# A change to a kernel

A Trainium2 kernel in raw Bass. Each change is traced through the code before it is run; then its result is given, and at the end why.

## The inputs

From the reference program:

~~~python
kernel_name = 'mk_adj_resnorm_d2_adj_r2_8bcbf5'
~~~

The reference program's inputs, by name, type and shape:

~~~text
x: float32 [512, 128]
adj: int32 [512, 512]
L0_gnn_edge_table: float32 [262144, 128]
L0_gnn_w_ih: float32 [384, 128]
L0_gnn_w_hh: float32 [384, 128]
L0_gnn_b_ih: float32 [384]
L0_gnn_b_hh: float32 [384]
L1_gnn_W: float32 [4, 128, 32]
L1_gnn_a: float32 [4, 64, 1]
~~~

## The kernel

This version passes the check below. Parts that the changes do not touch are left out, as marked.

~~~python
from contextlib import ExitStack
import concourse.bass as bass
from concourse import mybir
F32 = mybir.dt.float32
F16 = mybir.dt.float16
BF16 = mybir.dt.bfloat16
U32 = mybir.dt.uint32
I32 = mybir.dt.int32
ALU = mybir.AluOpType
ACT = mybir.ActivationFunctionType
P = 128
EPS = 1e-5
# ... lines 13 to 16 left out
def build_gnn(nc, x, adj, edge_table, w_ih, w_hh, b_ih, b_hh, w_gat, a_gat, out):
    N, H = x.shape
    Q = N // P
    NH, _, D = w_gat.shape
    G = 4
# ... lines 22 to 27 stand in the diff
    NGROUP = N // G
    assert H == P and NH * D == H and Q == 4
    with ExitStack() as ctx:
        def sb(name, shape, dt=F32):
            return ctx.enter_context(nc.sbuf_tensor(name, shape, dt))
        def ps(name, shape, dt=F32):
            return ctx.enter_context(nc.psum_tensor(name, shape, dt))
        def sem(name):
            return ctx.enter_context(nc.semaphore(name))
        x_sb = sb("x_sb", [P, Q, H])
        x_il = sb("x_il", [P, Q, H])
        adj_i = sb("adj_i", [P, Q, N], I32)
# ... lines 40 to 60 stand in the diff
        vals = sparse_area[:, 0:NC * (H + NH)].rearrange("p (c f) -> p c f", c=NC)
        zmax_f = sparse_area[0:NH, NC * (H + NH):NC * (H + NH) + S]
        zmax = sparse_area[0:NH, NC * (H + NH) + S:NC * (H + NH) + 2 * S]
# ... lines 64 to 66 left out
        iota_s = sb("iota_s", [P, S], F16)
        node_id = sb("node_id", [P, Q])
        slot_half = sb("slot_half", [P, NC])
# ... lines 70 to 76 stand in the diff
        xres = y
        ones_adj = sb("ones_adj", [P, N], F16)
        prefix = sb("prefix", [P, Q, N], F16)
# ... lines 80 to 91 left out
        colhot = sb("colhot", [P, Q, S], F16)
        rowhotT = sb("rowhotT", [P, NC, N])
        sgn = sb("sgn", [P, 2, N], F16)
        cnt = sb("cnt", [P, NC])
        row1 = sb("row1", [P, NC])
        row0 = sb("row0", [P, NC])
# ... lines 98 to 103 stand in the diff
        jrow = sb("jrow", [P, S], F16)
        rrow = sb("rrow", [NH, S + 2])
        newrow = sb("newrow", [NH, S + 1])
        edge = sb("edge", [P, NC, H])
        xg = sb("xg", [P, NC, H])
        eprod = sb("eprod", [P, NC, H])
# ... lines 110 to 115 left out
        z_sb = sb("z_sb", [P, NC, NH])
        z2 = sb("z2", [P, NC, NH])
        p_edge = sb("p_edge", [P, NC, NH])
        dinv = sb("dinv", [P, Q, NH])
        g_r = sb("g_r", [P, Q, H])
# ... lines 121 to 126 stand in the diff
        mhalf = sb("mhalf", [P, Q])
        rstd = sb("rstd", [P, Q])
# ... lines 129 to 135 stand in the diff
        m1 = sb("m1", [P, NH])
        nmax = sb("nmax", [P, NH])
        e_sb = T_buf[:].rearrange("p b g f -> p (b g f)")[:, NH * N:2 * NH * N].rearrange("p (n j) -> p n j", n=NH)
        p_sb = prod[:].rearrange("p b g f -> p (b g f)")[:, 0:NH * N].rearrange("p (n j) -> p n j", n=NH)
# ... lines 140 to 146 stand in the diff
        ps_t = [ps(f"ps_t{k}", [P, 4, P]) for k in range(2)]
# ... lines 148 to 162 stand in the diff
        s_const = sem("s_const"); s_biasrow = sem("s_biasrow"); s_abd = sem("s_abd")
        s_wide = sem("s_wide"); s_wa = sem("s_wa"); s_wacp = sem("s_wacp")
        s_adjf = sem("s_adjf"); s_neg = sem("s_neg")
        s_tp = sem("s_tp"); s_tc = sem("s_tc")
        s_prod = sem("s_prod"); s_acol = sem("s_acol"); s_agg = sem("s_agg"); s_aggc = sem("s_aggc")
        s_gate = sem("s_gate"); s_rz = sem("s_rz"); s_dv = sem("s_dv"); s_nn = sem("s_nn"); s_npre = sem("s_npre")
# ... lines 169 to 175 stand in the diff
        s_rr = sem("s_rr"); s_rrc = sem("s_rrc"); s_xg = sem("s_xg"); s_xgc = sem("s_xgc")
        s_edge = [sem(f"s_edge{c}") for c in range(NC)]
        s_ep = sem("s_ep"); s_rT = sem("s_rT"); s_aggs = sem("s_aggs"); s_aggT = sem("s_aggT")
        s_emp = sem("s_emp"); s_er = sem("s_er"); s_erc = sem("s_erc"); s_new = sem("s_new")
        s_uv3 = sem("s_uv3"); s_z = sem("s_z"); s_zs = sem("s_zs"); s_zT = sem("s_zT"); s_zm = sem("s_zm"); s_mT = sem("s_mT")
        s_hg = sem("s_hg"); s_mean = sem("s_mean"); s_meanc = sem("s_meanc"); s_ze = sem("s_ze"); s_pe = sem("s_pe")
        s_vals = sem("s_vals"); s_num = sem("s_num"); s_ds = sem("s_ds"); s_dd = sem("s_dd"); s_pl = sem("s_pl")
        s_o = sem("s_o"); s_out = sem("s_out")
        x_v = x.rearrange("(p q) h -> p q h", q=Q)
# ... lines 185 to 188 left out
        def batch(b):
            return slice(b * BS, (b + 1) * BS)
        @block.sync
# ... lines 192 to 199 stand in the diff
                for b in range(NBUF):
                    sp.dma_start(T_buf[:, b], T_v[b * G:(b + 1) * G].rearrange("i p f -> p i f")).then_inc(s_T[b], 16)
                with sp.Fori(0, NGROUP // NBUF - 1) as it:
                    for b in range(NBUF):
                        sp.wait_ge(s_prod, it * NBUF + b + 1)
                        src = T_v[bass.ds((it * NBUF + b + NBUF) * G, G)].rearrange("i p f -> p i f")
                        sp.dma_start(T_buf[:, b], src).then_inc(s_T[b], 16)
            sp.wait_ge(s_o, 1)
            sp.dma_start(out_v, out_sb[:]).then_inc(s_out, 16)
            sp.wait_ge(s_out, 16)
        @block.gpsimd
        def _(pool):
            nc.gpsimd.memset(ident[:], 0.0).then_inc(s_const, 1)
            nc.gpsimd.memset(headmask[:], 1.0).then_inc(s_const, 1)
            nc.gpsimd.memset(upper16[:], 0.0).then_inc(s_const, 1)
            nc.gpsimd.iota(iota_s[:], [[1, S]], base=0, channel_multiplier=0,
                           allow_small_or_imprecise_dtypes=True).then_inc(s_iota, 1)
            nc.gpsimd.iota(node_id[:], [[1, Q]], base=0, channel_multiplier=Q,
                           allow_small_or_imprecise_dtypes=True).then_inc(s_iota, 1)
            nc.gpsimd.iota(slot_id[:], [[P, NC]], base=0, channel_multiplier=1,
                           allow_small_or_imprecise_dtypes=True).then_inc(s_iota, 1)
            pool.wait_ge(s_const, 3)
            nc.gpsimd.affine_select(out=ident[:], in_=ident[:], compare_op=ALU.not_equal, fill=1.0, base=0,
                                    pattern=[[-1, P]], channel_multiplier=1).then_inc(s_const, 1)
            nc.gpsimd.affine_select(out=headmask[:], in_=headmask[:], compare_op=ALU.is_ge, fill=0.0, base=0,
                                    pattern=[[-D, NH]], channel_multiplier=1).then_inc(s_const, 1)
            nc.gpsimd.affine_select(out=upper16[:], in_=upper16[:], compare_op=ALU.is_ge, fill=1.0, base=0,
                                    pattern=[[-1, P]], channel_multiplier=1).then_inc(s_const, 1)
            pool.wait_ge(s_const, 6)
            nc.gpsimd.affine_select(out=headmask[:], in_=headmask[:], compare_op=ALU.is_ge, fill=0.0, base=D - 1,
                                    pattern=[[D, NH]], channel_multiplier=-1).then_inc(s_const, 1)
            pool.wait_ge(s_xi, 16)
            nc.gpsimd.tensor_copy(x3[:, 0], x_il[:]).then_inc(s_x3, 1)
            pool.wait_ge(s_x3, 1)
            nc.gpsimd.tensor_tensor(xres[:], x_il[:], x3[:, 0], ALU.subtract).then_inc(s_x3, 1)
            pool.wait_ge(s_x3, 2)
            nc.gpsimd.tensor_copy(x3[:, 1], xres[:]).then_inc(s_x3, 1)
            pool.wait_ge(s_x3, 3)
            nc.gpsimd.tensor_tensor(x3[:, 2], xres[:], x3[:, 1], ALU.subtract).then_inc(s_x3, 1)
            for b in range(NB):
                pool.wait_ge(s_idx, b + 1)
                for c in range(b * B, (b + 1) * B):
# ... lines 242 to 251 stand in the diff
                pool.wait_ge(s_adjT, Q)
                with pool.Fori(0, NGROUP // 2) as it:
                    for par in range(2):
                        pool.wait_ge(s_agg, it * 2)
                        src = adjT[:].rearrange("p j (q i) -> p j q i", q=Q)[:, :, :, bass.ds(it * 2 + par, 1)]
                        nc.gpsimd.tensor_copy(acol[:, par].unsqueeze(3), src).then_inc(s_acol, 1)
            for k in range(2):
                pool.wait_ge(s_var, k + 1)
# ... lines 260 to 287 stand in the diff
                    act.wait_ge(s_sel, c + 1)
                    nc.scalar.activation(sgn[:, c % 2, 0:N - 1], sel_bank[c % 2][:, 0:N - 1], ACT.Sign, scale=-1.0,
                                         bias=slot_half[:, c:c + 1], accum_out=cnt[:, c:c + 1])
                    nc.scalar.copy(row1[:, c:c + 1], sel_bank[c % 2][:, N - 1:N]).then_inc(s_cnt, 1)
# ... lines 292 to 312 stand in the diff
            nc.scalar.copy(aggT[:].rearrange("h t p -> h (t p)"), agg_bank).then_inc(s_aggT, 1)
            sparse = act.value_load(flag[0:1, 0:1], min_val=0, max_val=1)
            with act.If(sparse == 0):
                for j in range(Q):
                    act.wait_ge(s_adjTp, j + 1)
                    nc.scalar.copy(adjT[:, j], ps_t[j % 2][:].rearrange("p q i -> p (q i)")).then_inc(s_adjT, 1)
                with act.Fori(0, NGROUP // 2) as it:
                    for par in range(2):
                        act.wait_ge(s_agg, it * 2 + par + 1)
                        dst = aggT[:].rearrange("h t p -> h (t p)")[:, bass.ds((it * 2 + par) * G, G)]
                        nc.scalar.copy(dst, ps_ab[par][:, 0:G]).then_inc(s_aggc, 1)
            act.wait_ge(s_gate, 1)
            nc.scalar.activation(g_r[:], ps_gate[0][:], ACT.Tanh, scale=0.5).then_inc(s_rz, 1)
            nc.scalar.activation(g_z[:], ps_gate[1][:], ACT.Tanh, scale=0.5).then_inc(s_rz, 1)
            act.wait_ge(s_npre, 1)
# ... lines 328 to 385 stand in the diff
                for c in range(b * B, (b + 1) * B):
                    if c >= 2:
                        pe.wait_ge(s_cnt, c - 1)
                    for q in range(Q):
                        mm = nc.tensor.matmul(sel_bank[c % 2], rowhot[:, q, c * P:(c + 1) * P], pos[:, q],
                                              start=(q == 0), stop=(q == Q - 1))
# ... lines 392 to 420 stand in the diff
            def aggregate(b):
                for c in range(b * B, (b + 1) * B):
                    pe.wait_ge(s_rT, c + 1)
                    pe.wait_ge(s_ep, c + 1)
                    mm = nc.tensor.matmul(agg_bank, eprod[:, c], rowhotT[:, c], start=(c == 0), stop=(c == NC - 1))
# ... lines 426 to 453 stand in the diff
                pe.wait_ge(s_aggT, 1)
                for j in range(Q):
                    if j >= 2:
                        pe.wait_ge(s_adjT, j - 1)
# ... lines 458 to 460 left out
                    mm.then_inc(s_adjTp, 1)
# ... lines 462 to 473 left out
            for k in range(3):
                for q in range(Q):
                    mm = nc.tensor.matmul(ps_gate[k][:, q], aggT[:, q], wT[:, k], start=False, stop=(q == Q - 1))
            mm.then_inc(s_gate, 1)
            pe.wait_ge(s_x1, 1)
            for q in range(Q):
                mm = nc.tensor.transpose(ps_t[0][:, q], x1[:, q], ident[:])
# ... lines 481 to 491 stand in the diff
                for n in range(NH):
# ... lines 493 to 499 stand in the diff
                        if n >= 2:
                            pe.wait_ge(s_ptc, t * NH + n - 1)
                        for j in range(Q):
                            mm = nc.tensor.transpose(ps_t[n % 2][:, j], p_sb[:, n, j * P:(j + 1) * P], ident[:])
# ... lines 504 to 509 left out
            with pe.Else():
                pe.wait_ge(s_uv3, 1)
                for b in range(NB):
                    for c in range(b * B, (b + 1) * B):
# ... lines 514 to 517 left out
                                             start=(q == 0), stop=False)
                        for q in range(Q):
                            mm = nc.tensor.matmul(at, colhot[:, q, c * P:(c + 1) * P],
# ... lines 521 to 530 stand in the diff
                        mm = nc.tensor.transpose(zT_bank[b][0:NH, (c - b * B) * P:(c - b * B + 1) * P], z2[:, c], ident[:])
                    mm.then_inc(s_zT, 1)
# ... lines 533 to 550 stand in the diff
                    pe.wait_ge(s_vals, c // B + 1)
                    for q in range(Q):
                        nc.tensor.matmul(num_bank[q // 2][:, q % 2], rowhotT[:, c].rearrange("s (p q) -> s q p", q=Q)[:, q],
# ... lines 554 to 559 left out
        def _(dve):
            chain = [0]
            def link(ins):
                chain[0] += 1
                ins.then_inc(s_dv, 1)
                dve.wait_ge(s_dv, chain[0])
            nc.vector.memset(ones_adj[:], 1.0).then_inc(s_c16, 1)
            nc.vector.memset(ones16[:], 1.0).then_inc(s_c16, 1)
            nc.vector.memset(ones_f[:], 1.0).then_inc(s_c16, 1)
# ... lines 569 to 573 left out
            nc.vector.memset(rrow[:, 0:1], -1.0)
            nc.vector.memset(rrow[:, S + 1:S + 2], -1.0)
            dve.wait_ge(s_bias, 32)
            for k in range(2):
                nc.vector.tensor_tensor(bias_row[:, k], bias_in[:, 0, k:k + 1].broadcast_to([1, Q, H]),
# ... lines 579 to 591 stand in the diff
                t = nc.vector.tensor_tensor_scan(prefix[:, q], ones_adj[:], adj_i[:, q], 0.0, ALU.mult, ALU.add)
            link(t)
            link(nc.vector.tensor_copy(deg16, prefix[:, :, N - 1]))
            nc.vector.tensor_reduce(sums[:, 1:2], deg16, AX, ALU.add).then_inc(s_sum, 1)
# ... lines 596 to 598 left out
            nc.vector.tensor_copy(base[:], ps_b[:, 0:Q]).then_inc(s_basec, 1)
            dve.wait_ge(s_basec, 1)
            def row_onehot(b):
                for q in range(Q):
                    nc.vector.tensor_scalar(is_ge[:, q], iota_s[:, batch(b)], base[:, q:q + 1], None, ALU.is_ge)
                    t = nc.vector.tensor_scalar(is_lt[:, q], iota_s[:, batch(b)], cum[:, q:q + 1], None, ALU.is_lt)
# ... lines 605 to 610 stand in the diff
            nc.vector.tensor_scalar(pos[:, :, N - 1], node_id[:], 1.0, None, ALU.add).then_inc(s_pos, 1)
            def edge_index(b):
                cs = slice(b * B, (b + 1) * B)
                dve.wait_ge(s_cnt, (b + 1) * B)
                link(nc.vector.tensor_scalar(rowoff[:, cs], row1[:, cs], float(N), (N - 1) / 2 - N, ALU.mult, ALU.add))
# ... lines 616 to 621 stand in the diff
                link(nc.vector.tensor_scalar(row0[:, cs], row1[:, cs], -1.0, None, ALU.add))
            def col_onehot(b):
                dve.wait_ge(s_jrc, b + 1)
                for q in range(Q):
                    t = nc.vector.tensor_scalar(colhot[:, q, batch(b)], jrow[:, batch(b)], node_id[:, q:q + 1], None,
                                                ALU.is_equal)
                t.then_inc(s_col, 1)
            def row_onehot_T(b):
                for c in range(b * B, (b + 1) * B):
# ... lines 631 to 668 stand in the diff
                dve.wait_ge(s_xi, 16)
                with dve.Fori(0, NGROUP // NBUF) as it:
                    for b in range(NBUF):
                        dve.wait_ge(s_T[b], it * 16 + 16)
                        dve.wait_ge(s_agg, it * NBUF)
                        xb = x_il[:].rearrange("p q h -> p (q h)").unsqueeze(1).broadcast_to([P, G, Q * H])
                        nc.vector.tensor_tensor(prod[:, b % 2], T_buf[:, b], xb, ALU.mult).then_inc(s_prod, 1)
            dve.wait_ge(s_rz, 1)
# ... lines 677 to 687 stand in the diff
                link(t)
                for q in range(Q):
                    t = nc.vector.bn_aggr(mv[:, q], st6[:, q])
                link(t)
                nc.vector.tensor_scalar(epsv[:], mv[:, :, 1], EPS, None, ALU.add).then_inc(s_var, 1)
                dve.wait_ge(s_rstd, k)
                for q in range(Q):
                    t = nc.vector.tensor_scalar(dst[:, q], src[:, q], mv[:, q, 0:1], rstd[:, q:q + 1],
                                                ALU.subtract, ALU.mult)
# ... lines 697 to 703 stand in the diff
                with dve.Fori(0, Q) as t:
                    at = [0]
                    per = 5 + NH
# ... lines 707 to 711 left out
                    for n in range(NH):
                        ins = nc.vector.tensor_tensor(vm[:, n], ps_v[n][:].rearrange("p q h -> p (q h)"),
# ... lines 714 to 724 left out
                    for n in range(NH):
                        dve.wait_ge(s_pt, t * NH + n + 1)
                        nc.vector.tensor_copy(pT[:, n], ps_t[n % 2][:]).then_inc(s_ptc, 1)
                    dve.wait_ge(s_p, t * NH + NH)
                    nc.vector.reciprocal(rinv[:], rsum[:]).then_inc(s_ri, 1)
                    dve.wait_ge(s_ri, t + 1)
# ... lines 731 to 734 left out
            with dve.Else():
# ... lines 736 to 738 left out
                    ins.then_inc(s_ds, 1)
                    dve.wait_ge(s_ds, steps[0])
                slink(nc.vector.tensor_copy(uv3[:, :, :, 0], u_sb[:]))
# ... lines 742 to 747 stand in the diff
                nc.vector.scalar_tensor_tensor(z2[:], z_sb[:], SLOPE, z_sb[:], ALU.mult, ALU.max).then_inc(s_zs, 1)
                for b in range(NB):
                    dve.wait_ge(s_zT, b + 1)
                    first = 0.0 if b == 0 else zmax_f[:, b * BS - 1:b * BS]
                    slink(nc.vector.tensor_tensor_scan(zmax_f[:, batch(b)], newrow[:, batch(b)], zT_bank[b][0:NH, 0:BS],
                                                       first, ALU.add, ALU.max))
                nc.vector.tensor_tensor_scan(zmax[:, ::-1], newrow[:, S:0:-1], zmax_f[:, ::-1],
                                             0.0, ALU.add, ALU.max).then_inc(s_zm, 1)
                dve.wait_ge(s_mT, 1)
                nc.vector.tensor_tensor(z_sb[:], z2[:], z_bank[:, 0:NC * NH].rearrange("p (c n) -> p c n", c=NC),
                                        ALU.subtract).then_inc(s_ze, 1)
                dve.wait_ge(s_pe, 1)
                for b in range(NB):
                    cs = slice(b * B, (b + 1) * B)
# ... lines 762 to 797 left out
~~~

## The check

Each version is built for the chip and then run in the instruction-level simulator with its race detector on. The run must end, and the outputs must be finite and agree with the reference within bounds. A version can fail by a data race, a semaphore race, a deadlock, NaN or inf, wrong values, a read of memory that it has not written, or a refusal by the build. The simulator fills memory that was never written with NaN and refuses most reads of bytes that still belong to an earlier tile. The race detector takes semaphore waits and drains, with what follows from them, as order. Queue order serves between TensorE's matmuls and transposes, except in the row-tile case below; on another engine it does not order a compute instruction's write after an earlier compute instruction's read, whatever the distance. It also counts as data races, when nothing orders them, two engines on one PSUM bank and 32-partition quadrant, reads included; two matmuls from different row tiles of one tiling mode into one bank and quadrant; and two Pool instructions in which different Q7 cores both read or both write the same 16 partitions, the cores being counted from each operand's start partition. A wait on an engine's compute instruction covers its earlier compute instructions. Most reads of SBUF or PSUM bytes last written under another tensor's name are refused, padding included.

## Change 1, to the kernel above

~~~diff
--- before.py
+++ after.py
@@ -22,6 +22,7 @@
     NBUF = 2
     NC = 9
     B = 3
+    BPE = 1
     NB = NC // B
     S = NC * P
     BS = B * P
@@ -40,21 +41,21 @@
         wih_sb = sb("wih_sb", [P, 3, H])
         whh_sb = sb("whh_sb", [P, 3, H])
         bias_in = sb("bias_in", [1, 2, 3, H])
-        wg_sb = sb("wg_sb", [P, NH, D])
+        wcat = sb("wcat", [P, H + 2 * NH])
         a_col = sb("a_col", [P, 2])
         ident = sb("ident", [P, P])
         ones_row = sb("ones_row", [1, P])
         bias_row = sb("bias_row", [1, 4, Q, H])
         headmask = sb("headmask", [P, NH])
-        colhot32 = sb("colhot32", [P, Q, S])
-        dense_area = colhot32[:].rearrange("p q s -> p (q s)")
-        adj_f = dense_area[:, 0:Q * N].rearrange("p (q j) -> p q j", q=Q)
-        negm = dense_area[:, Q * N:2 * Q * N].rearrange("p (q j) -> p q j", q=Q)
+        adj_f_all = sb("adj_f", [P, Q, N])
+        adj_f = adj_f_all[:]
+        negm_all = sb("negm", [P, Q, N])
+        negm = negm_all[:]
         adjT = sb("adjT", [P, Q, N])
         xT = sb("xT", [P, Q, P])
         wT = sb("wT", [P, 7, P])
         a_bd = sb("a_bd", [P, 2, NH])
-        wa = sb("wa", [P, 2 * NH])
+        wa = wcat[:, H:H + 2 * NH]
         wa_wide = sb("wa_wide", [P, NH, P])
         T_buf = sb("T_buf", [P, NBUF, G, Q * H])
         sparse_area = T_buf[:].rearrange("p b g f -> p (b g f)")
@@ -70,7 +71,7 @@
         upper16 = sb("upper16", [P, P], F16)
         ones16 = sb("ones16", [P, P], F16)
         ident16 = sb("ident16", [P, P], F16)
-        mean_col = sb("mean_col", [P, 1])
+        mean_col = sb("mean_col", [P, 1], BF16)
         ones_f = sb("ones_f", [P, P])
         x3 = sb("x3", [P, 3, Q, H], BF16)
         y = sb("y", [P, Q, H])
@@ -98,6 +99,8 @@
         slot_id = sb("slot_id", [P, NC])
         rowoff = sb("rowoff", [P, NC])
         eidx_f = sb("eidx_f", [P, NC])
+        sidx_f = sb("sidx_f", [P, NC])
+        sidx = sb("sidx", [P, NC], U32)
         eidx = sb("eidx", [P, NC], U32)
         jcast = sb("jcast", [P, NC, P], F16)
         rcast = sb("rcast", [P, NC, NH], F16)
@@ -121,6 +124,7 @@
         g_z = sb("g_z", [P, Q, H])
         g_n = sb("g_n", [P, Q, H])
         g_t = sb("g_t", [P, Q, H])
+        g_t2 = sb("g_t2", [P, Q, H])
         st6 = sb("st6", [P, Q, 6])
         mv = sb("mv", [P, Q, 2])
         epsv = sb("epsv", [P, Q])
@@ -129,7 +133,9 @@
         x1 = sb("x1", [P, Q, H])
         x1T = sb("x1T", [P, Q, P])
         x1T_il = x1T[:].rearrange("h t p -> h (t p)").rearrange("h (s q) -> h q s", q=Q)
-        h_sb = sb("h_sb", [P, Q, H])
+        h3 = sb("h3", [P, 3, Q, H], BF16)
+        hres = y
+        h_sb = g_t
         u_sb = sb("u_sb", [P, Q, 2 * NH])
         vm = T_buf[:].rearrange("p b g f -> p (b g f)")[:, 0:NH * N].rearrange("p (n j) -> p n j", n=NH)
         vmax = sb("vmax", [P, NH])
@@ -140,7 +146,7 @@
         rsum = sb("rsum", [P, NH])
         rinv = sb("rinv", [P, NH])
         pT = prod[:].rearrange("p b g f -> p (b g f)")[:, NH * N:2 * NH * N].rearrange("p (n q i) -> p n q i", n=NH, q=Q)
-        hp = sb("hp", [P, Q, H])
+        hp = g_t2
         out_sb = g_n
         ps_gate = [ps(f"ps_gate{k}", [P, Q, H]) for k in range(4)]
         ps_v = ps_gate
@@ -148,15 +154,19 @@
         ps_a = ps("ps_a", [P, Q, P])
         ps_b = ps("ps_b", [P, 512])
         sel_bank = [ps_t[k][:].rearrange("p q i -> p (q i)") for k in range(2)]
-        xg_bank = [ps_a[:].rearrange("p q i -> p (q i)"), ps_gate[3][:].rearrange("p q h -> p (q h)")]
+        xg_bank = ps_a[:].rearrange("p q i -> p (q i)")
+        rrow_bank = sel_bank
+        proj_bank = [t.rearrange("p q f -> p (q f)")[:, 0:2 * (H + 2 * NH)].rearrange("p (q f) -> p q f", q=2)
+                     for t in (ps_a[:], ps_gate[1][:])]
         agg_bank = ps_b[:]
         z_bank = ps_gate[0][:].rearrange("p q h -> p (q h)")
         zT_bank = [ps_t[0][:].rearrange("p q i -> p (q i)"), ps_t[1][:].rearrange("p q i -> p (q i)"),
+                   ps_b[:]]
+        hg_bank = [ps_gate[2][:].rearrange("p q h -> p (q h)"), ps_gate[3][:].rearrange("p q h -> p (q h)"),
                    ps_gate[1][:].rearrange("p q h -> p (q h)")]
-        hg_bank = [ps_gate[2][:].rearrange("p q h -> p (q h)"), ps_gate[3][:].rearrange("p q h -> p (q h)"), ps_b[:]]
         num_bank = [ps_t[k][:].rearrange("p q i -> p (q i)")[:, 0:2 * (H + NH)].rearrange("p (q f) -> p q f", q=2)
                     for k in range(2)]
-        row_bank = ps_gate[2][:].rearrange("p q h -> p (q h)")
+        row_bank = ps_gate[3][:].rearrange("p q h -> p (q h)")
         ps_ab = [ps_a[:].rearrange("p q i -> p (q i)"), ps_b[:]]
         s_x = sem("s_x"); s_xi = sem("s_xi"); s_adj = [sem(f"s_adj{q}") for q in range(Q)]; s_w = sem("s_w"); s_bias = sem("s_bias"); s_ac = sem("s_ac")
         s_T = [sem(f"s_T{b}") for b in range(NBUF)]
@@ -169,7 +179,7 @@
         s_var = sem("s_var"); s_rstd = sem("s_rstd"); s_x1 = sem("s_x1")
         s_h = sem("s_h"); s_hc = sem("s_hc"); s_v = sem("s_v")
         s_e = sem("s_e"); s_p = sem("s_p"); s_pt = sem("s_pt"); s_ptc = sem("s_ptc"); s_att = sem("s_att")
-        s_slot = sem("s_slot"); s_hnc = sem("s_hnc"); s_basec = sem("s_basec"); s_adjTp = sem("s_adjTp"); s_adjT = sem("s_adjT"); s_x1T = sem("s_x1T"); s_uc = sem("s_uc"); s_ri = sem("s_ri"); s_iota = sem("s_iota"); s_c16 = sem("s_c16"); s_x3 = sem("s_x3"); s_scan = sem("s_scan"); s_sq = sem("s_sq")
+        s_slot = sem("s_slot"); s_whh = sem("s_whh"); s_sidx = sem("s_sidx"); s_xs = [sem(f"s_xs{c}") for c in range(NC)]; s_h3 = sem("s_h3"); s_hres = sem("s_hres"); s_hnc = sem("s_hnc"); s_basec = sem("s_basec"); s_adjTp = sem("s_adjTp"); s_adjT = sem("s_adjT"); s_x1T = sem("s_x1T"); s_uc = sem("s_uc"); s_ri = sem("s_ri"); s_iota = sem("s_iota"); s_c16 = sem("s_c16"); s_x3 = sem("s_x3"); s_scan = sem("s_scan"); s_sq = sem("s_sq")
         s_sum = sem("s_sum"); s_base = sem("s_base"); s_tot = sem("s_tot"); s_flag = sem("s_flag"); s_pos = sem("s_pos")
         s_hn = sem("s_hn"); s_row = sem("s_row"); s_sel = sem("s_sel"); s_cnt = sem("s_cnt"); s_idx = sem("s_idx")
         s_cast = sem("s_cast"); s_jr = sem("s_jr"); s_jrc = sem("s_jrc"); s_col = sem("s_col"); s_c32 = sem("s_c32")
@@ -192,8 +202,9 @@
         def _(sp):
             for q in range(Q):
                 sp.dma_start(adj_i[:, q], adj_v[:, q]).then_inc(s_adj[q], 16)
+            sp.dma_start(whh_sb[:], w_hh.rearrange("(g p) h -> p g h", p=P)).then_inc(s_whh, 16)
             sp.dma_start(wih_sb[:], w_ih.rearrange("(g p) h -> p g h", p=P)).then_inc(s_w, 16)
-            sp.dma_start(whh_sb[:], w_hh.rearrange("(g p) h -> p g h", p=P)).then_inc(s_w, 16)
+            sp.dma_start(x_il[:], x_v).then_inc(s_xi, 16)
             sp.wait_ge(s_flag, 1)
             sparse = sp.value_load(flag[0:1, 0:1], min_val=0, max_val=1)
             with sp.If(sparse == 0):
@@ -242,10 +253,12 @@
                     nc.gpsimd.indirect_dma_start(
                         out=edge[:, c], out_offset=None, in_=edge_table,
                         in_offset=bass.IndirectOffsetOnAxis(ap=eidx[:, c:c + 1], axis=0)).then_inc(s_edge[c], 16)
-            pool.wait_ge(s_col, NB)
-            for q in range(Q):
-                t = nc.gpsimd.tensor_copy(colhot32[:, q], colhot[:, q])
-            t.then_inc(s_c32, 1)
+                if b >= BPE:
+                    pool.wait_ge(s_sidx, b - BPE + 1)
+                    for c in range(b * B, (b + 1) * B):
+                        nc.gpsimd.indirect_dma_start(
+                            out=xg[:, c], out_offset=None, in_=x,
+                            in_offset=bass.IndirectOffsetOnAxis(ap=sidx[:, c:c + 1], axis=0)).then_inc(s_xs[c], 16)
             pool.wait_ge(s_flag, 1)
             sparse = pool.value_load(flag[0:1, 0:1], min_val=0, max_val=1)
             with pool.If(sparse == 0):
@@ -260,28 +273,28 @@
                 nc.gpsimd.tensor_tensor(rstd[:], epsv[:], mhalf[:], ALU.pow).then_inc(s_rstd, 1)
         @block.scalar
         def _(act):
-            act.dma_start(x_sb[:], x.rearrange("(t p) h -> p t h", p=P)).then_inc(s_x, 16)
-            act.dma_start(x_il[:], x_v).then_inc(s_xi, 16)
-            act.dma_start(wg_sb[:], w_gat.rearrange("n p d -> p n d")).then_inc(s_w, 16)
             act.dma_start(bias_in[:, 0], b_ih.rearrange("(a g h) -> a g h", a=1, g=3)).then_inc(s_bias, 16)
             act.dma_start(bias_in[:, 1], b_hh.rearrange("(a g h) -> a g h", a=1, g=3)).then_inc(s_bias, 16)
+            act.dma_start(x_sb[:], x.rearrange("(t p) h -> p t h", p=P)).then_inc(s_x, 16)
+            act.dma_start(wcat[:, 0:H].rearrange("p (n d) -> p n d", n=NH), w_gat.rearrange("n p d -> p n d"))\
+                .then_inc(s_w, 16)
             with nc.allow_non_contiguous_dma(reason="256 attention weights"):
                 for n in range(NH):
                     act.dma_start(a_col[n * D:(n + 1) * D, :],
                                   a_gat[n, :, 0].rearrange("(k d) -> d k", k=2)).then_inc(s_ac, 16)
             act.wait_ge(s_tp, 1)
             nc.scalar.copy(xT[:], ps_t[0][:]).then_inc(s_tc, 1)
-            act.wait_ge(s_tp, 2)
-            nc.scalar.copy(wT[:, 0:4], ps_t[1][:]).then_inc(s_tc, 1)
-            act.wait_ge(s_tp, 3)
-            nc.scalar.copy(wT[:, 4:7], ps_t[0][:, 0:3]).then_inc(s_tc, 1)
-            act.wait_ge(s_wa, 1)
-            nc.scalar.copy(wa[:], ps_b[:, 0:2 * NH]).then_inc(s_wacp, 1)
             for q in range(Q):
                 act.wait_ge(s_adj[q], 16)
             nc.scalar.activation(rowhotT[:, 0:Q], adj_i[:], ACT.Square, accum_out=sums[:, 0:1]).then_inc(s_sq, 1)
+            act.wait_ge(s_tp, 2)
+            nc.scalar.copy(wT[:, 4:7], ps_t[1][:, 0:3]).then_inc(s_tc, 1)
+            act.wait_ge(s_tp, 3)
+            nc.scalar.copy(wT[:, 0:4], ps_a[:]).then_inc(s_tc, 1)
             act.wait_ge(s_hn, 1)
             nc.scalar.copy(hn_sb[:], ps_gate[3][:]).then_inc(s_hnc, 1)
+            act.wait_ge(s_wa, 1)
+            nc.scalar.copy(wa, ps_b[:, 0:2 * NH]).then_inc(s_wacp, 1)
             act.wait_ge(s_slot, 1)
             def count(b):
                 for c in range(b * B, (b + 1) * B):
@@ -292,21 +305,21 @@
             def keep_jrow(b):
                 act.wait_ge(s_jr, b + 1)
                 nc.scalar.copy(jrow[:, batch(b)], row_bank[:, 0:BS]).then_inc(s_jrc, 1)
-            def keep_xg_rrow(b):
+            def keep_xg(b):
                 act.wait_ge(s_xg, b + 1)
-                nc.scalar.copy(xg[:, b * B:(b + 1) * B].rearrange("p c h -> p (c h)"), xg_bank[b % 2][:, 0:BS])\
+                nc.scalar.copy(xg[:, b * B:(b + 1) * B].rearrange("p c h -> p (c h)"), xg_bank[:, 0:BS])\
                     .then_inc(s_xgc, 1)
-                act.wait_ge(s_rr, b + 1)
-                nc.scalar.copy(rrow[:, 1 + b * BS:1 + (b + 1) * BS], row_bank[0:NH, 0:BS]).then_inc(s_rrc, 1)
             count(0)
             count(1)
             keep_jrow(0)
             count(2)
-            keep_xg_rrow(0)
+            for b in range(BPE):
+                keep_xg(b)
             keep_jrow(1)
-            keep_xg_rrow(1)
             keep_jrow(2)
-            keep_xg_rrow(2)
+            for b in range(NB):
+                act.wait_ge(s_rr, b + 1)
+                nc.scalar.copy(rrow[:, 1 + b * BS:1 + (b + 1) * BS], rrow_bank[b % 2][0:NH, 0:BS]).then_inc(s_rrc, 1)
             act.wait_ge(s_er, 1)
             nc.scalar.copy(erow[:].rearrange("a q p -> a (q p)"), row_bank[0:1, :]).then_inc(s_erc, 1)
             act.wait_ge(s_aggs, 1)
@@ -328,58 +341,63 @@
             nc.scalar.activation(g_n[:], g_n[:], ACT.Tanh).then_inc(s_nn, 1)
             act.wait_ge(s_h, 1)
             nc.scalar.copy(x1T[:], ps_t[0][:]).then_inc(s_x1T, 1)
-            act.wait_ge(s_h, 3)
-            nc.scalar.copy(h_sb[:], ps_a[:]).then_inc(s_hc, 1)
+            act.wait_ge(s_uc, 1)
             with act.If(sparse == 0):
+                for k in range(2):
+                    t = nc.scalar.copy(h_sb[:, 2 * k:2 * k + 2], proj_bank[k][:, :, 0:H])
+                t.then_inc(s_hc, 1)
                 with act.Fori(0, Q) as t:
                     for n in range(NH):
                         act.wait_ge(s_e, t * NH + n + 1)
                         nc.scalar.activation(p_sb[:, n], e_sb[:, n], ACT.Exp, bias=nmax[:, n:n + 1],
                                              accum_out=rsum[:, n:n + 1]).then_inc(s_p, 1)
             with act.Else():
+                for k in range(2):
+                    t = nc.scalar.copy(h3[:, 0, 2 * k:2 * k + 2], proj_bank[k][:, :, 0:H])
+                t.then_inc(s_h3, 1)
+                act.wait_ge(s_hres, 1)
+                nc.scalar.copy(h3[:, 1], hres[:]).then_inc(s_h3, 1)
                 act.wait_ge(s_mean, 1)
                 nc.scalar.copy(meanrow[:, 0:H], ps_a[0:1, 0].rearrange("a i -> a i")).then_inc(s_meanc, 1)
                 act.wait_ge(s_ze, 1)
                 nc.scalar.activation(p_edge[:], z_sb[:], ACT.Exp).then_inc(s_pe, 1)
         @block.tensor
         def _(pe):
+            pe.wait_ge(s_biasrow, 1)
+            for k in range(4):
+                nc.tensor.matmul(ps_gate[k][:], ones_row[:], bias_row[:, k].rearrange("a q h -> a (q h)"),
+                                 start=True, stop=False)
             pe.wait_ge(s_const, 4)
             pe.wait_ge(s_x, 16)
             for q in range(Q):
                 mm = nc.tensor.transpose(ps_t[0][:, q], x_sb[:, q], ident[:])
             mm.then_inc(s_tp, 1)
-            pe.wait_ge(s_w, 48)
-            for g in range(3):
-                nc.tensor.transpose(ps_t[1][:, g], wih_sb[:, g], ident[:])
-            nc.tensor.transpose(ps_t[1][:, 3], wg_sb[:].rearrange("p n d -> p (n d)"), ident[:]).then_inc(s_tp, 1)
-            pe.wait_ge(s_tc, 1)
-            for g in range(3):
-                mm = nc.tensor.transpose(ps_t[0][:, g], whh_sb[:, g], ident[:])
-            mm.then_inc(s_tp, 1)
-            pe.wait_ge(s_tc, 3)
-            pe.wait_ge(s_abd, 1)
-            nc.tensor.matmul(ps_b[:, 0:2 * NH], wT[:, 3], a_bd[:].rearrange("p k n -> p (k n)"),
-                             start=True, stop=True).then_inc(s_wa, 1)
-            def bias(k):
-                nc.tensor.matmul(ps_gate[k][:], ones_row[:], bias_row[:, k].rearrange("a q h -> a (q h)"),
-                                 start=True, stop=False)
-            pe.wait_ge(s_biasrow, 1)
-            for k, g in ((3, 2), (0, 0), (1, 1)):
-                bias(k)
-                for q in range(Q):
-                    mm = nc.tensor.matmul(ps_gate[k][:, q], xT[:, q], wT[:, 4 + g], start=False,
-                                          stop=(k == 3 and q == Q - 1))
-                if k == 3:
-                    mm.then_inc(s_hn, 1)
-            pe.wait_ge(s_wacp, 1)
+            pe.wait_ge(s_const, 6)
+            pe.wait_ge(s_c16, 3)
             pe.wait_ge(s_sum, 1)
             for n in range(Q):
                 mm = nc.tensor.matmul(ps_b[:, 0:Q], upper16[:] if n == 0 else ones16[:], deg_pad[:, Q - n:2 * Q - n],
                                       start=(n == 0), stop=(n == Q - 1))
             mm.then_inc(s_base, 1)
+            pe.wait_ge(s_whh, 16)
+            for g in range(3):
+                mm = nc.tensor.transpose(ps_t[1][:, g], whh_sb[:, g], ident[:])
+            mm.then_inc(s_tp, 1)
+            pe.wait_ge(s_w, 32)
+            for g in range(3):
+                nc.tensor.transpose(ps_a[:, g], wih_sb[:, g], ident[:])
+            nc.tensor.transpose(ps_a[:, 3], wcat[:, 0:H], ident[:]).then_inc(s_tp, 1)
             pe.wait_ge(s_sq, 1)
             pe.wait_ge(s_basec, 1)
             nc.tensor.matmul(ps_b[:, 0:2], ones_f[:], sums[:], start=True, stop=True).then_inc(s_tot, 1)
+            def hidden(k, g):
+                for q in range(Q):
+                    mm = nc.tensor.matmul(ps_gate[k][:, q], xT[:, q], wT[:, 4 + g], start=False,
+                                          stop=(k == 3 and q == Q - 1))
+                return mm
+            pe.wait_ge(s_tc, 2)
+            hidden(3, 2).then_inc(s_hn, 1)
+            hidden(0, 0)
             def select(b):
                 pe.wait_ge(s_row, b + 1)
                 pe.wait_ge(s_pos, 1)
@@ -392,29 +410,30 @@
                     mm.then_inc(s_sel, 1)
             def source_row(b):
                 pe.wait_ge(s_cast, b + 1)
-                if b >= 1:
-                    pe.wait_ge(s_rrc, b)
+                if b == 0:
+                    pe.wait_ge(s_hnc, 1)
+                else:
+                    pe.wait_ge(s_jrc, b)
                 for c in range(b * B, (b + 1) * B):
                     mm = nc.tensor.matmul(row_bank[:, (c - b * B) * P:(c - b * B + 1) * P], jcast[:, c], ident16[:],
                                           start=True, stop=True)
                 mm.then_inc(s_jr, 1)
             def target_row(b):
-                pe.wait_ge(s_jrc, b + 1)
+                if b >= 2:
+                    pe.wait_ge(s_rrc, b - 1)
                 for c in range(b * B, (b + 1) * B):
-                    mm = nc.tensor.matmul(row_bank[0:NH, (c - b * B) * P:(c - b * B + 1) * P], rcast[:, c], ident16[:],
-                                          start=True, stop=True)
+                    mm = nc.tensor.matmul(rrow_bank[b % 2][0:NH, (c - b * B) * P:(c - b * B + 1) * P], rcast[:, c],
+                                          ident16[:], start=True, stop=True)
                 mm.then_inc(s_rr, 1)
             def source_features(b):
                 pe.wait_ge(s_col, b + 1)
-                if b == 0:
-                    pe.wait_ge(s_x3, 4)
-                    pe.wait_ge(s_hnc, 1)
-                if b >= 2:
-                    pe.wait_ge(s_xgc, b - 1)
+                pe.wait_ge(s_x3, 4)
+                if b >= 1:
+                    pe.wait_ge(s_xgc, b)
                 for c in range(b * B, (b + 1) * B):
                     for q in range(Q):
                         for k in range(3):
-                            mm = nc.tensor.matmul(xg_bank[b % 2][:, (c - b * B) * P:(c - b * B + 1) * P],
+                            mm = nc.tensor.matmul(xg_bank[:, (c - b * B) * P:(c - b * B + 1) * P],
                                                   colhot[:, q, c * P:(c + 1) * P], x3[:, k, q],
                                                   start=(q == 0 and k == 0), stop=(q == Q - 1 and k == 2))
                 mm.then_inc(s_xg, 1)
@@ -426,28 +445,31 @@
                 if b == NB - 1:
                     mm.then_inc(s_aggs, 1)
             select(0)
+            hidden(1, 1)
+            pe.wait_ge(s_tc, 3)
+            pe.wait_ge(s_abd, 1)
+            pe.wait_ge(s_flag, 1)
+            nc.tensor.matmul(ps_b[:, 0:2 * NH], wT[:, 3], a_bd[:].rearrange("p k n -> p (k n)"),
+                             start=True, stop=True).then_inc(s_wa, 1)
             select(1)
             source_row(0)
             select(2)
-            source_features(0)
-            target_row(0)
+            pe.wait_ge(s_wacp, 1)
+            for b in range(BPE):
+                source_features(b)
             source_row(1)
-            pe.wait_ge(s_flag, 1)
+            source_row(2)
+            pe.wait_ge(s_cnt, NC)
+            for b in range(NB):
+                target_row(b)
             aggregate(0)
-            source_features(1)
-            target_row(1)
-            source_row(2)
             aggregate(1)
-            source_features(2)
-            target_row(2)
-            pe.wait_ge(s_rrc, NB)
+            pe.wait_ge(s_jrc, NB)
             pe.wait_ge(s_emp, 1)
             for q in range(Q):
                 mm = nc.tensor.transpose(row_bank[0:1, q * P:(q + 1) * P], empty[:, q:q + 1], ident[:])
             mm.then_inc(s_er, 1)
             aggregate(2)
-            pe.wait_ge(s_erc, 1)
-            bias(2)
             sparse = pe.value_load(flag[0:1, 0:1], min_val=0, max_val=1)
             with pe.If(sparse == 0):
                 pe.wait_ge(s_adjf, 1)
@@ -481,11 +503,7 @@
             mm.then_inc(s_h, 1)
             pe.wait_ge(s_x1T, 1)
             for q in range(Q):
-                mm = nc.tensor.matmul(ps_b[:, q * 2 * NH:(q + 1) * 2 * NH], x1T_il[:, q], wa[:], start=True, stop=True)
-            mm.then_inc(s_h, 1)
-            for q in range(Q):
-                mm = nc.tensor.matmul(ps_a[:, q], x1T_il[:, q], wg_sb[:].rearrange("p n d -> p (n d)"),
-                                      start=True, stop=True)
+                mm = nc.tensor.matmul(proj_bank[q // 2][:, q % 2], x1T_il[:, q], wcat[:], start=True, stop=True)
             mm.then_inc(s_h, 1)
             with pe.If(sparse == 0):
                 pe.wait_ge(s_wide, 1)
@@ -493,7 +511,6 @@
                     mm = nc.tensor.matmul(ps_v[n][:], wa_wide[:, n], x1T_il, start=True, stop=True)
                 mm.then_inc(s_v, 1)
                 pe.wait_ge(s_hc, 1)
-                pe.wait_ge(s_uc, 1)
                 with pe.Fori(0, Q) as t:
                     for n in range(NH):
                         pe.wait_ge(s_p, t * NH + n + 1)
@@ -521,10 +538,6 @@
                                                   uv3[:, q, 0:NH].rearrange("p n k -> p (n k)"),
                                                   start=False, stop=(q == Q - 1))
                 mm.then_inc(s_z, 1)
-                pe.wait_ge(s_hc, 1)
-                for q in range(Q):
-                    mm = nc.tensor.matmul(ps_a[0:1, 0], mean_col[:], h_sb[:, q], start=(q == 0), stop=(q == Q - 1))
-                mm.then_inc(s_mean, 1)
                 pe.wait_ge(s_zs, 1)
                 for b in range(NB):
                     for c in range(b * B, (b + 1) * B):
@@ -533,18 +546,23 @@
                 def gather_h(b):
                     for c in range(b * B, (b + 1) * B):
                         for q in range(Q):
-                            mm = nc.tensor.matmul(hg_bank[b][:, (c - b * B) * P:(c - b * B + 1) * P],
-                                                  colhot32[:, q, c * P:(c + 1) * P], h_sb[:, q],
-                                                  start=(q == 0), stop=(q == Q - 1))
+                            for k in range(3):
+                                mm = nc.tensor.matmul(hg_bank[b][:, (c - b * B) * P:(c - b * B + 1) * P],
+                                                      colhot[:, q, c * P:(c + 1) * P], h3[:, k, q],
+                                                      start=(q == 0 and k == 0), stop=(q == Q - 1 and k == 2))
                     mm.then_inc(s_hg, 1)
-                pe.wait_ge(s_c32, 1)
-                pe.wait_ge(s_uc, 1)
+                pe.wait_ge(s_h3, 3)
                 gather_h(0)
-                gather_h(1)
+                for k in range(3):
+                    for q in range(Q):
+                        mm = nc.tensor.matmul(ps_a[0:1, 0], mean_col[:], h3[:, k, q], start=(k == 0 and q == 0),
+                                              stop=(k == 2 and q == Q - 1))
+                mm.then_inc(s_mean, 1)
                 pe.wait_ge(s_zm, 1)
                 for c in range(NC):
                     mm = nc.tensor.transpose(z_bank[:, c * NH:(c + 1) * NH], zmax[:, c * P:(c + 1) * P], ident[0:NH, 0:NH])
                 mm.then_inc(s_mT, 1)
+                gather_h(1)
                 gather_h(2)
                 pe.wait_ge(s_meanc, 1)
                 for c in range(NC):
@@ -579,13 +597,6 @@
                                         bias_in[:, 1, k:k + 1].broadcast_to([1, Q, H]), ALU.add)
             nc.vector.tensor_copy(bias_row[:, 2], bias_in[:, 0, 2:3].broadcast_to([1, Q, H]))
             nc.vector.tensor_copy(bias_row[:, 3], bias_in[:, 1, 2:3].broadcast_to([1, Q, H])).then_inc(s_biasrow, 1)
-            dve.wait_ge(s_const, 7)
-            nc.vector.tensor_copy(ident16[:], ident[:])
-            dve.wait_ge(s_iota, 3)
-            nc.vector.tensor_scalar(slot_half[:], slot_id[:], 0.5, None, ALU.add).then_inc(s_slot, 1)
-            dve.wait_ge(s_ac, 16 * NH)
-            nc.vector.tensor_scalar(a_bd[:, 0], headmask[:], a_col[:, 0:1], None, ALU.mult)
-            nc.vector.tensor_scalar(a_bd[:, 1], headmask[:], a_col[:, 1:2], None, ALU.mult).then_inc(s_abd, 1)
             dve.wait_ge(s_c16, 1)
             for q in range(Q):
                 dve.wait_ge(s_adj[q], 16)
@@ -605,6 +616,13 @@
                 link(t)
                 nc.vector.tensor_tensor(rowhot[:, :, batch(b)], is_ge[:], is_lt[:], ALU.mult).then_inc(s_row, 1)
             row_onehot(0)
+            dve.wait_ge(s_const, 7)
+            nc.vector.tensor_copy(ident16[:], ident[:])
+            dve.wait_ge(s_iota, 3)
+            nc.vector.tensor_scalar(slot_half[:], slot_id[:], 0.5, None, ALU.add).then_inc(s_slot, 1)
+            dve.wait_ge(s_ac, 16 * NH)
+            nc.vector.tensor_scalar(a_bd[:, 0], headmask[:], a_col[:, 0:1], None, ALU.mult)
+            nc.vector.tensor_scalar(a_bd[:, 1], headmask[:], a_col[:, 1:2], None, ALU.mult).then_inc(s_abd, 1)
             for q in range(Q):
                 t = nc.vector.tensor_scalar(pos[:, q], prefix[:, q], base[:, q:q + 1], POS_MAX, ALU.add, ALU.min)
             link(t)
@@ -616,6 +634,10 @@
                 link(nc.vector.scalar_tensor_tensor(eidx_f[:, cs], cnt[:, cs], 0.5, rowoff[:, cs], ALU.mult, ALU.add))
                 nc.vector.tensor_scalar(eidx[:, cs], eidx_f[:, cs], 0.0, float(N * N - 1), ALU.max, ALU.min)\
                     .then_inc(s_idx, 1)
+                if b >= BPE:
+                    link(nc.vector.tensor_scalar(sidx_f[:, cs], cnt[:, cs], 0.5, (N - 1) / 2, ALU.mult, ALU.add))
+                    nc.vector.tensor_scalar(sidx[:, cs], sidx_f[:, cs], 0.0, float(N - 1), ALU.max, ALU.min)\
+                        .then_inc(s_sidx, 1)
                 nc.vector.tensor_scalar(jcast[:, cs], cnt[:, cs].unsqueeze(2).broadcast_to([P, B, P]),
                                         0.5, (N - 1) / 2, ALU.mult, ALU.add)
                 nc.vector.tensor_copy(rcast[:, cs], row1[:, cs].unsqueeze(2).broadcast_to([P, B, NH])).then_inc(s_cast, 1)
@@ -631,38 +653,40 @@
                     nc.vector.tensor_scalar(rowhotT[:, c], iota_s[:, 0:N], row0[:, c:c + 1], None, ALU.is_equal)\
                         .then_inc(s_rT, 1)
             def products(b):
-                dve.wait_ge(s_xgc, b + 1)
+                if b < BPE:
+                    dve.wait_ge(s_xgc, b + 1)
                 for c in range(b * B, (b + 1) * B):
                     dve.wait_ge(s_edge[c], 16)
+                    if b >= BPE:
+                        dve.wait_ge(s_xs[c], 16)
                     nc.vector.tensor_tensor(eprod[:, c], edge[:, c], xg[:, c], ALU.mult).then_inc(s_ep, 1)
             row_onehot(1)
-            edge_index(0)
-            row_onehot(2)
-            edge_index(1)
-            col_onehot(0)
             dve.wait_ge(s_tot, 1)
             link(nc.vector.tensor_copy(totals[:], ps_b[:, 0:2]))
             link(nc.vector.tensor_tensor(same[:], totals[:, 0:1], totals[:, 1:2], ALU.is_equal))
             nc.vector.scalar_tensor_tensor(flag[:], totals[:, 1:2], float(S), same[:], ALU.is_le, ALU.mult)\
                 .then_inc(s_flag, 1)
+            edge_index(0)
+            row_onehot(2)
+            edge_index(1)
+            col_onehot(0)
             edge_index(2)
             row_onehot_T(0)
-            col_onehot(1)
             products(0)
             row_onehot_T(1)
-            col_onehot(2)
             products(1)
             row_onehot_T(2)
+            col_onehot(1)
+            col_onehot(2)
             products(2)
             dve.wait_ge(s_rrc, NB)
             link(nc.vector.tensor_tensor(newrow[:], rrow[:, 1:S + 2], rrow[:, 0:S + 1], ALU.not_equal))
             nc.vector.tensor_scalar(newrow[:], newrow[:], NEG, None, ALU.mult).then_inc(s_new, 1)
             sparse = dve.value_load(flag[0:1, 0:1], min_val=0, max_val=1)
             with dve.If(sparse == 0):
-                dve.wait_ge(s_c32, 1)
                 nc.vector.tensor_copy(adj_f, adj_i[:]).then_inc(s_adjf, 1)
                 dve.wait_ge(s_wacp, 1)
-                nc.vector.tensor_copy(wa_wide[:], wa[:, 0:NH].unsqueeze(2).broadcast_to([P, NH, P])).then_inc(s_wide, 1)
+                nc.vector.tensor_copy(wa_wide[:], wcat[:, H:H + NH].unsqueeze(2).broadcast_to([P, NH, P])).then_inc(s_wide, 1)
                 nc.vector.tensor_scalar(negm.rearrange("p q (j s) -> p q j s", j=Q),
                                         adj_i[:].rearrange("p q (s j) -> p q j s", j=Q), 0.0, NEG, ALU.is_le, ALU.mult)\
                     .then_inc(s_neg, 1)
@@ -677,11 +701,12 @@
             link(nc.vector.scalar_tensor_tensor(g_t[:], g_r[:], 1.0, hn_sb[:], ALU.add, ALU.mult))
             nc.vector.scalar_tensor_tensor(g_n[:], g_t[:], 0.5, ps_gate[2][:], ALU.mult, ALU.add).then_inc(s_npre, 1)
             dve.wait_ge(s_rz, 2)
+            nc.vector.tensor_scalar(g_t2[:], g_z[:], -0.5, 0.5, ALU.mult, ALU.add)
+            link(nc.vector.tensor_scalar(g_z[:], g_z[:], 0.5, 1.5, ALU.mult, ALU.add))
+            nc.vector.tensor_tensor(g_z[:], g_z[:], x_sb[:], ALU.mult)
             dve.wait_ge(s_nn, 1)
-            link(nc.vector.tensor_tensor(g_t[:], x_sb[:], g_n[:], ALU.subtract))
-            nc.vector.tensor_tensor(y[:], x_sb[:], g_n[:], ALU.add)
-            link(nc.vector.scalar_tensor_tensor(g_t[:], g_z[:], 1.0, g_t[:], ALU.add, ALU.mult))
-            link(nc.vector.scalar_tensor_tensor(y[:], g_t[:], 0.5, y[:], ALU.mult, ALU.add))
+            link(nc.vector.tensor_tensor(y[:], g_n[:], g_t2[:], ALU.mult))
+            link(nc.vector.tensor_tensor(y[:], y[:], g_z[:], ALU.add))
             def layernorm(src, dst, done, k):
                 for q in range(Q):
                     t = nc.vector.bn_stats(st6[:, q], src[:, q])
@@ -697,7 +722,9 @@
                 t.then_inc(done, 1)
             layernorm(y, x1, s_x1, 1)
             dve.wait_ge(s_h, 2)
-            nc.vector.tensor_copy(u_sb[:], ps_b[:, 0:Q * 2 * NH].rearrange("p (q n) -> p q n", q=Q)).then_inc(s_uc, 1)
+            for k in range(2):
+                t = nc.vector.tensor_copy(u_sb[:, 2 * k:2 * k + 2], proj_bank[k][:, :, H:H + 2 * NH])
+            t.then_inc(s_uc, 1)
             dve.wait_ge(s_uc, 1)
             with dve.If(sparse == 0):
                 dve.wait_ge(s_v, 1)
@@ -742,6 +769,13 @@
                 slink(nc.vector.tensor_tensor(uvres[:], u_sb[:], uv3[:, :, :, 0], ALU.subtract))
                 slink(nc.vector.tensor_copy(uv3[:, :, :, 1], uvres[:]))
                 nc.vector.tensor_tensor(uv3[:, :, :, 2], uvres[:], uv3[:, :, :, 1], ALU.subtract).then_inc(s_uv3, 1)
+                dve.wait_ge(s_h3, 1)
+                for k in range(2):
+                    t = nc.vector.tensor_tensor(hres[:, 2 * k:2 * k + 2], proj_bank[k][:, :, 0:H],
+                                                h3[:, 0, 2 * k:2 * k + 2], ALU.subtract)
+                t.then_inc(s_hres, 1)
+                dve.wait_ge(s_h3, 2)
+                nc.vector.tensor_tensor(h3[:, 2], hres[:], h3[:, 1], ALU.subtract).then_inc(s_h3, 1)
                 dve.wait_ge(s_z, 1)
                 slink(nc.vector.tensor_reduce(z_sb[:], z_bank[:, 0:NC * 3 * NH].rearrange("p (c n k) -> p c n k", c=NC, n=NH),
                                               AX, ALU.add))
~~~

### Trace

1. Inventory, in diff order.
 - Constants: `BPE = 1`.
 - SBUF: `wg_sb` and `wa` become `wcat`. `colhot32` is dropped and `adj_f_all`/`negm_all` are added. `mean_col` becomes BF16. `sidx_f`, `sidx`, `g_t2` and `h3` are new. `hres` aliases `y`, `h_sb` aliases `g_t`, `hp` aliases `g_t2`.
 - PSUM: `xg_bank` is only `ps_a`. `rrow_bank` is `ps_t[0/1]`. `proj_bank` is `ps_a`/`ps_gate[1]`. `zT_bank[2]` is `ps_b`. `hg_bank` is `ps_gate[2]`, `[3]`, `[1]`. `row_bank` is `ps_gate[3]`.
 - Semaphores: `s_whh`, `s_sidx`, nine `s_xs`, `s_h3`, `s_hres`.
 - SP: `whh_sb` goes on `s_whh`, and the `x_il` load moves here.
 - Pool: the `colhot32` copies go; gathers of `x` rows come in for b >= 1.
 - ACT: the start is reordered (`Square`, `wT` copies, `hn_sb`, then `wa`), and the keep functions and the h3 branch change.
 - PE: all four biases come first, then the base sums, transposes, totals, `hidden`, selects, the `wa` product later, and new gathers.
 - DVE: `ident16`/`slot_half`/`a_bd` come later, the flag earlier, plus `sidx`, blend arithmetic, `u_sb` and `hres`.

2. Space. `colhot32` was 4*1152*4 = 18432 bytes per partition; the two new masks take 2*4*512*4 = 16384. `h3` adds 3072 and `g_t2` 2048, while the old `h_sb` and `hp` free 4096. `wcat` at 544 replaces 512 + 32. The two sidx tensors add 72. The net is below the passing version, so no refusal comes from space.

3. Early DMA counts. Is `s_w >= 32` the right total? `wih_sb` gives 16 and `wcat` gives 16, so 32 means both have landed. `whh_sb` has its own `s_whh` at 16. `x_il` still increments `s_xi` by 16, once. These waits match their producers.

4. Early PSUM banks. `ps_t[0]` holds the x transposes (`s_tp` = 1), and ACT copies them (`s_tc` = 1). `ps_t[1]` holds the whh transposes (`s_tp` = 2), copied with `s_tc` = 2. `ps_a` holds wih and wcat (`s_tp` = 3), copied with `s_tc` = 3. `hidden(3, 2)` waits `s_tc >= 2`, which covers `xT` and `wT[:, 4:7]`. Select writes `ps_t[0]` and `ps_t[1]` only after that wait, so both copies have ended. These banks are ordered.

5. `ps_b` at the start. The base sums write `ps_b`, DVE copies them and raises `s_basec`, and PE waits on it before the totals. DVE reads the totals and raises `s_flag` through a chained sequence, and the `wa` product waits `s_flag >= 1`. So the new place of the `wa` product is free of a bank conflict with the totals read. What remains is whether that new place is reachable.

6. ACT walked up to its first count. In order:
 - wait `s_tp` 1, copy;
 - waits on `s_adj`, `Square`, `s_sq`;
 - wait `s_tp` 2, copy; wait `s_tp` 3, copy;
 - `act.wait_ge(s_hn, 1)`, copy `hn_sb`, `s_hnc`;
 - `act.wait_ge(s_wa, 1)`, copy `wa`, `s_wacp`;
 - `act.wait_ge(s_slot, 1)`, then `count(0)`.
 The first increment of `s_cnt` is in `count`, at c = 0: `nc.scalar.copy(row1[:, c:c + 1], ...).then_inc(s_cnt, 1)`. It therefore stands behind `s_wa >= 1`.

7. PE walked over the same stretch. Biases wait on `s_biasrow`. The transposes give `s_tp` = 1. The base sums wait on `s_sum`, which comes from DVE's scans and not from ACT. whh gives `s_tp` = 2, wih/wcat give 3. `s_sq` is raised by ACT without help from a later PE instruction. The totals follow, then `s_tc >= 2`, `hidden(3, 2)` raising `s_hn` = 1, and `hidden(0, 0)`. Nothing blocks so far. Next comes `select(0)`, then `hidden(1, 1)`, then the waits on `s_tc` 3, `s_abd`, `s_flag`, then the product with `.then_inc(s_wa, 1)`.

8. `select(0)` by hand, with B = 3, so c = 0, 1, 2.
 - It waits `s_row >= 1` and `s_pos >= 1`, both raised by DVE.
 - c = 0: no count wait, writes `ps_t[0]`, `s_sel` = 1.
 - c = 1: no count wait, writes `ps_t[1]`, `s_sel` = 2.
 - c = 2: `if c >= 2: pe.wait_ge(s_cnt, c - 1)` waits `s_cnt >= 1`, because `sel_bank[0]` is reused.
 Can `s_cnt` reach 1? By step 6 it needs ACT past `s_wa >= 1`. By step 7 `s_wa` is raised only by the PE instruction after `select(0)`. PE at c = 2 waits for ACT, and ACT waits for PE.

9. Does another line open this circle? The old PE increment of `s_wa` stood before the selects and is deleted; the new one is the only printed increment. The old ACT wait on `s_wa` also stood before `count(0)`, which was harmless because PE reached the product first. Both queues issue in program order, and the semaphore wait blocks the instructions behind it. TensorE's pull-ahead, as the Trainium skill's TensorE page states, concerns LDWEIGHTS only, and matmuls stay in program order. No engine skips ahead.

10. DVE in this state. It finishes `row_onehot(0)`, the constants, pos, `row_onehot(1)`, the totals and the flag, then waits in `edge_index(0)` for `s_cnt >= 3`. That never comes. Pool waits on `s_idx >= 1`, also never raised. SP may read the flag, but the sparse path then waits on `s_o`. All engines stop.

11. Remaining places, briefly. `source_row(0)` waits `s_hnc` before reusing `ps_gate[3]`, and `target_row` follows `s_cnt >= NC`, so both row banks are guarded. The `proj_bank` matmuls write `ps_gate[1]` after `s_x1`, itself behind `s_rz`. `h3` reaches 3 through ACT, ACT, DVE, with `s_hres` between. `mean_col` in BF16 matches `h3` in a matmul. No refusal or earlier fault shows in them, and all are past the stop except the build-time shapes.

12. Weighing. The circle `select(0)` at c = 2 -> `s_cnt` -> `s_wa` -> after `select(0)` depends on no data and no schedule. It is met before any gather or output. No race was found ahead of it. The forecast is a deadlock.

Verdict before the run: it deadlocks (chance of passing: 2 in 100).

### Result

The version deadlocked.

~~~text
DeadlockException: Deadlock detected!
simulate(): machine quiescent with 42 timeline(s) still parked — deadlock:
  core 0 I-107: parked on SemWait { wait: SyncWait { sync_type: semaphore, id: 219, ant_name: Some("s_o"), wait_mode: sem_ge_imm, wait_value: Some(1), wait_reg: None }, receive_overhead_ns: 0 }
  core 0 I-1107: parked on SemWait { wait: SyncWait { sync_type: semaphore, id: 175, ant_name: Some("s_cnt"), wait_mode: sem_ge_imm, wait_value: Some(3), wait_reg: None }, receive_overhead_ns: 7 }
  core 0 I-137: parked on SemWait { wait: SyncWait { sync_type: semaphore, id: 176, ant_name: Some("s_idx"), wait_mode: sem_ge_imm, wait_value: Some(1), wait_reg: None }, receive_overhead_ns: 8 }
  core 0 I-251: parked on SemWait { wait: SyncWait { sync_type: semaphore, id: 115, ant_name: Some("s_wa"), wait_mode: sem_ge_imm, wait_value: Some(1), wait_reg: None }, receive_overhead_ns: 8 }
[cut]
~~~

## Trying a fix

Step 8 found it: I-251 on `s_wa` >= 1 is ACT ahead of `count(0)`, and I-1107 on `s_cnt` >= 3 is DVE's `edge_index(0)`. The list is cut before PE's line. Moving ACT's copy after `count(0)` suffices and keeps PE's new order.

~~~diff
--- before.py
+++ after.py
@@ -294,6 +294,4 @@
             act.wait_ge(s_hn, 1)
             nc.scalar.copy(hn_sb[:], ps_gate[3][:]).then_inc(s_hnc, 1)
-            act.wait_ge(s_wa, 1)
-            nc.scalar.copy(wa, ps_b[:, 0:2 * NH]).then_inc(s_wacp, 1)
             act.wait_ge(s_slot, 1)
             def count(b):
@@ -311,4 +309,6 @@
                     .then_inc(s_xgc, 1)
             count(0)
+            act.wait_ge(s_wa, 1)
+            nc.scalar.copy(wa, ps_b[:, 0:2 * NH]).then_inc(s_wacp, 1)
             count(1)
             keep_jrow(0)
@@ -702,5 +702,5 @@
             nc.vector.scalar_tensor_tensor(g_n[:], g_t[:], 0.5, ps_gate[2][:], ALU.mult, ALU.add).then_inc(s_npre, 1)
             dve.wait_ge(s_rz, 2)
-            nc.vector.tensor_scalar(g_t2[:], g_z[:], -0.5, 0.5, ALU.mult, ALU.add)
+            link(nc.vector.tensor_scalar(g_t2[:], g_z[:], -0.5, 0.5, ALU.mult, ALU.add))
             link(nc.vector.tensor_scalar(g_z[:], g_z[:], 0.5, 1.5, ALU.mult, ALU.add))
             nc.vector.tensor_tensor(g_z[:], g_z[:], x_sb[:], ALU.mult)
~~~

`count(0)` now frees `select(0)`, PE reaches the product, and `s_wacp` still precedes `aggregate(0)` on `ps_b`. DVE also reads `g_z` for `g_t2`, then overwrites `g_z` with no wait between. A `link` adds that wait too. `s_dv` is counted by `link` itself, and no space is added. The remaining risk is a fault in the left-out tail. Chance of passing: 80 in 100.

The patched version passed the check.

The run confirms that the deadlock is gone; the patched version was not run on a chip. The moved copy cures it, giving up only the copy's place ahead of `count(0)`. The `link` on `g_t2` answers the check's rule that queue order on VectorE does not order a write after an earlier read; no run showed a race at that line. Moving the `wa` product ahead of `select(0)` would also break the circle, but takes back that move.

## Why change 1 failed

The rule comes from the code: a semaphore wait holds back what follows on its engine. The Trainium skill's TensorE page lets only LDWEIGHTS be pulled ahead, with ScalarE strictly FIFO. Before the change the same ScalarE wait also preceded `count(0)`, but the product that raises `s_wa` preceded every `select`. A chip would hang too (not run).

The trace in hindsight. The forecast of a deadlock was right, by the true cause. Steps 6, 7 and 8 decided it, and they hold; none of them rested on left-out lines. Recounting the space step gives 18432 bytes removed against 16384 + 3072 + 2048 - 4096 + 72 = 17480 added, so the total shrinks by 952; `mean_col`, which the step leaves out, went from 4 bytes to 2 and can only add to that. The later buffers of step 11 were not reached in the failing run; the patched version keeps those lines, and its pass finds nothing there, on the branch that the run took, that this checker objects to.

To carry over. When an instruction that raises a semaphore is moved behind a wait on its own engine, list what the engine that answers that wait must itself wait for first, through other engines too. If that list needs the moved increment, neither engine gets past its wait. Here the wait was the reuse of a PSUM bank inside a loop.
